# A change to a kernel

A Trainium2 kernel in raw Bass for eight cores. Each change is traced through the code before it is run; then its result is given, and at the end why.

## The inputs

The reference program's inputs, by name, type and shape, before any split over the cores:

~~~text
L0_attn_x: float32 [4, 4096, 1024]
L0_attn_ln1_w: float32 [1024]
L0_attn_ln1_b: float32 [1024]
L0_attn_qkv_w: float32 [3072, 1024]
L0_attn_qkv_b: float32 [3072]
L0_attn_proj_w: float32 [1024, 1024]
L0_attn_proj_b: float32 [1024]
L0_attn_ln2_w: float32 [1024]
L0_attn_ln2_b: float32 [1024]
L0_attn_fc1_w: float32 [4096, 1024]
L0_attn_fc1_b: float32 [4096]
L0_attn_fc2_w: float32 [1024, 4096]
L0_attn_fc2_b: float32 [1024]
L0_ffn_w1: float32 [8, 1024, 512]
L0_ffn_b1: float32 [8, 512]
L0_ffn_w2: float32 [8, 512, 1024]
L0_ffn_b2: float32 [8, 1024]
L0_ffn_centroids: float32 [8, 1024]
L0_ffn_w_route: float32 [8, 1024]
L0_c: float32 [4, 1024]
L0_wmod: float32 [1024, 6144]
~~~

## The kernel

This version passes the check below. Parts that the changes do not touch are left out, as marked.

~~~python
import numpy as np
import ml_dtypes
import concourse.bass as bass
import concourse.mybir as mybir
from concourse.bass_utils import run_bass_kernel_spmd
F32 = mybir.dt.float32
BF16 = mybir.dt.bfloat16
U32 = mybir.dt.uint32
AF = mybir.ActivationFunctionType
ALU = mybir.AluOpType
AX = mybir.AxisListType
ts = bass.ts
D = 1024
TOK = 128
NT_OWN = 16
# ... lines 16 to 19 left out
NEXP = 8
DEXP = 512
EPS = 1e-5
NT_A = 12
# ... lines 24 to 29 stand in the diff
class Sem:
    def __init__(self, h):
# ... lines 32 to 34 left out
    def bump(self, k=1):
        self.n += k
        return (self, k)
class Emitter:
# ... lines 39 to 42 left out
    def wait(self, eng, sem, val):
        if val > 0:
            self.on(eng, lambda e, s=sem.h, v=val: e.wait_ge(s, v))
    def op(self, eng, fn, inc=None):
        if inc is None:
            self.on(eng, fn)
        else:
            sem, k = inc
            self.on(eng, lambda e, f=fn, s=sem.h, kk=k: f(e).then_inc(s, kk))
class Arena:
    def __init__(self, nc, base, top):
        b0 = (base + 31) & ~31
        nbytes = ((top - b0) // 32) * 32
        big = nc.alloc_sbuf_tensor_at("arena", [128, nbytes], mybir.dt.uint8,
                                      offset=b0)
        self.views = {d: big.bitcast(d).ap() for d in (F32, BF16, U32)}
# ... lines 59 to 61 left out
    def alloc(self, name, shape, dtype):
        esz = 2 if dtype == BF16 else 4
        elems = int(np.prod(shape[1:]))
        off = (self.off + 31) & ~31
        assert off + elems * esz <= self.top, (
            f"SBUF arena overflow: {name} {elems * esz}B at {off}")
# ... lines 68 to 73 stand in the diff
        return nc.dram_tensor(name, list(shape), dtype, kind="ExternalInput").ap()
    x_ext = din("x_ext", [NT_EXT * TOK, D])
    wqkvT = din("wqkvT", [D, 3 * D])
    wprojT = din("wprojT", [D, D])
    wfc1T = din("wfc1T", [D, DFF])
    wfc2T = din("wfc2T", [DFF, D])
    w1_in = din("w1_in", [NEXP, D, DEXP])
    w2_in = din("w2_in", [NEXP, DEXP, D])
    wmod = din("wmod", [D, 6 * D])
    wrouteT = din("wrouteT", [D, NEXP])
    cent_in = din("cent_in", [NEXP, D])
    b2_in = din("b2_in", [NEXP, D])
    qkvb_fm = din("qkvb_fm", [128, 24])
    projb_row = din("projb_row", [1, D])
    fc1b_fm_in = din("fc1b_fm_in", [128, 32])
    fc2b_row = din("fc2b_row", [1, D])
    b1_row = din("b1_row", [1, NEXP * DEXP])
    ln1_fm = din("ln1_fm", [128, 16])
    ln2_fm = din("ln2_fm", [128, 16])
# ... lines 93 to 98 stand in the diff
    ident32_in = din("ident32_in", [128, 128])
    def scr(name, shape, dtype=F32):
        return nc.dram_tensor(name, list(shape), dtype, kind="Internal").ap()
    s_h = scr("s_h", [NT_OWN, TOK, D])
    s_x1 = scr("s_x1", [NT_OWN, TOK, D])
# ... lines 104 to 113 stand in the diff
    ones32 = sb("ones32", [1, 128], F32)
    ident_bf = sb("ident_bf", [128, 128], BF16)
    ident32 = sb("ident32", [128, 128], F32)
    b2_bf = sb("b2_bf", [NEXP, D], BF16)
# ... lines 118 to 121 left out
    def rs(i):
        return repl[:, i * D:(i + 1) * D]
    A = Arena(nc, nc.sbuf_base, nc.sbuf_top)
# ... lines 125 to 128 left out
    def bf(i):
        if i < 4:
            return pairs_ps[i // 2].ap()[:, (i % 2) * 512:(i % 2) * 512 + 512]
        return banks[i - 4].ap()
    def bb(i):
        if i < 4:
            return pairs_ps[i // 2].bitcast(BF16).ap()[
                :, (i % 2) * 1024:(i % 2) * 1024 + 1024]
        return banks[i - 4].bitcast(BF16).ap()
    E = Emitter()
    sem_stack = []
    def _alloc_sem(name):
        cm = nc.semaphore(name)
        h = cm.__enter__()
        sem_stack.append(cm)
# ... lines 144 to 152 left out
    def barrier():
        for eng in ENGS:
            E.op(eng, lambda e: e.drain(), inc=BAR.bump())
        tgt = BAR.n
        for eng in ENGS:
            E.wait(eng, BAR, tgt)
# ... lines 159 to 161 left out
    def need(eng, *toks):
        for tk in toks:
            if tk is None or had.get((eng, id(tk[0])), 0) >= tk[1]:
                continue
            had[(eng, id(tk[0]))] = tk[1]
            E.wait(eng, tk[0], tk[1])
    def run(eng, fn, *toks):
        need(eng, *toks)
        E.op(eng, fn, inc=ES[eng].bump())
        return (ES[eng], ES[eng].n)
# ... lines 172 to 174 left out
    def move(eng, dst, src, sem, *toks):
        need(eng, *toks)
        E.op(eng, lambda e: e.dma_start(dst, src), inc=sem.bump(16))
        return (sem, sem.n)
# ... lines 179 to 202 left out
    def v3(a, n):
        return a.rearrange("p (c w) -> p c w", c=n)
# ... lines 205 to 207 left out
    A.off = A.base
# ... lines 209 to 214 left out
    A.off = off_k
    wmod_a = A.alloc("wmod_a", [128, 8 * 2048], BF16)
    A.off = off_k2
# ... lines 218 to 224 left out
    A.off = off_h
# ... lines 226 to 228 left out
    A.off = off_p
    Pb = [A.alloc(f"Pb{i}", [128, 2 * WIN], BF16) for i in range(2)]
    pT = [A.alloc(f"pT{i}", [128, 2 * WIN], BF16) for i in range(2)]
    ao = A.alloc("ao", [128, D], BF16)
# ... lines 233 to 239 stand in the diff
    stx = [A.alloc(f"stx{i}", [128, 16], F32) for i in range(2)]
    sth = [A.alloc(f"sth{i}", [128, 16], F32) for i in range(2)]
# ... lines 242 to 245 left out
    cfm = A.alloc("cfm", [128, 8], F32)
    wr_st = A.alloc("wr_st", [128, 64], F32)
# ... lines 248 to 254 stand in the diff
    qT3 = v3(qT, 8)
    vR3 = v3(vR, 8)
    aT3 = [v3(a, 8) for a in aT]
    wm3 = v3(wmod_a, 8)
    cb3 = v3(cbc, 8)
# ... lines 260 to 262 left out
    dsem = {n: _alloc_sem(f"d_{n}") for n in (
# ... lines 264 to 266 left out
    T_c = move("sync", cfm[:, :], c_fm[:, :], dsem["c"])
    T_ln1 = move("sync", lnfm[:, :], ln1_fm[:, :], dsem["ln1"])
    T_qkbin = move("sync", qkb[:, :], qkvb_fm[:, :], dsem["qkb"])
    move("sync", ident_bf[:, :], ident_bf_in[:, :], dsem["id"])
    T_id = move("sync", ident32[:, :], ident32_in[:, :], dsem["id"])
    T_xl, T_a, T_hst, T_hrdy, T_tr = {}, {}, {}, {}, {}
    def load_x(e):
        T_xl[e] = move("sync", xr[e % 3][:, :], x_ext[ts(e, 128), :],
                       dsem[f"x{e % 3}"], T_a.get(e - 3), T_hst.get(e - 3))
# ... lines 276 to 278 left out
    move("sync", v3(wr_st, 8), wr_src, dsem["cen"])
    T_cen = move("sync", cent[:, :], cent_in[:, :], dsem["cen"])
    T_wm = [move("gpsimd", wm3[:, 2 * i:2 * i + 2, :],
                 wmod_s[:, 2 * i:2 * i + 2, 0:2048], dsem[f"wm{i}"])
# ... lines 283 to 285 left out
    for nm in ("K", "V", "Q"):
        T_w[nm] = move("gpsimd", wq3[:, :, COL[nm]:COL[nm] + 1024],
                       wqkv_s[:, :, COL[nm]:COL[nm] + 1024], dsem["w" + nm])
    T_wp = move("gpsimd", wp3, wproj_s, dsem["wP"])
    T_pb = move("gpsimd", projb_bf[0:1, :], projb_row[0:1, :], dsem["pb"])
    T_mk = move("gpsimd", mask_bf[0:1, :], maskrow[0:1, :], dsem["mk"])
    T_b2 = move("gpsimd", b2_bf[:, :], b2_in[:, :], dsem["b2"])
# ... lines 293 to 336 left out
    def ln_parts(e):
# ... lines 338 to 351 left out
        def p4():
            if 1 <= e <= 16:
                T_hst[e] = move("sync", s_h[e - 1, :, :], x[:, :],
                                dsem[f"sh{e % 3}"], T_hrdy[e])
# ... lines 356 to 378 left out
    def qk_unit(g, kind, m):
# ... lines 380 to 388 left out
        tk = mms(bf(FB[i])[:, 0:n],
                 [(wq3[:, k, c:c + 128], aT3[g % 2][:, k, lo * 128:hi * 128])
                  for k in range(8)], fdone[i], T_ws[kind],
                 *[T_aT[t0 + j] for j in range(lo, hi)])
        def evac():
            ring, dst = (8, qT3) if kind == "Q" else (12, kT3)
            p0 = ((t0 + lo) % ring) * 128
            fdone[i] = run("scalar", lambda en: en.activation(
                dst[:, m, p0:p0 + n], bf(FB[i])[:, 0:n], AF.Identity,
                bias=qkb[:, c // 128:c // 128 + 1],
                scale=QSCALE if kind == "Q" else 1.0), tk, T_wb[kind])
# ... lines 400 to 405 left out
        tk = mms(bf(FB[i])[:, :],
                 [(aT3[g % 2][:, k, ts(e % 4, 128)],
                   wq3[:, k, 2048 + n * 512:2048 + n * 512 + 512])
                  for k in range(8)], fdone[i], T_ws["V"], T_aT[e])
# ... lines 410 to 514 left out
    def proj_unit(e, n):
# ... lines 516 to 518 left out
        tk = mms(bf(FB[i])[:, :],
                 [(aoT[e % 2][:, ts(k, 128)], wp3[:, k, ts(n, 512)])
                  for k in range(8)]
                 + [(ones_bf[0:1, 0:128], c1_bf[0:1, ts(n, 512)])],
                 fdone[i], T_aoT[e], T_wp, T_c1)
        if n == 1:
            T_pj[e] = tk
        def evac():
# ... lines 527 to 529 left out
            if n == 1:
                T_x1st[t] = move("sync", s_x1[t, :, :], h2[t % 2][:, :],
                                 dsem[f"s1{t % 2}"], T_x1[t])
        return evac
    def load_h(t):
        T_h2l[t] = move("sync", h2[t % 2][:, :], s_h[t, :, :],
                        dsem[f"h{t % 2}"], T_hst[t + 1], T_x1st.get(t - 2))
# ... lines 537 to 562 left out
    tk = run("scalar", lambda e: e.activation(
        cssq[0:8, :], cent[0:8, :], AF.Square, accum_out=css[0:8, 0:1]), T_cen)
    tk = run("gpsimd", lambda e: e.tensor_scalar(
        css[0:8, 1:2], css[0:8, 0:1], 1e-24, None, ALU.max), tk)
    tk = run("gpsimd", lambda e: e.tensor_tensor(
        css[0:8, 0:1], css[0:8, 1:2], nhalf[0:8, :], ALU.pow), tk, T_nhalf)
    tk = run("vector", lambda e: e.tensor_scalar(
        cnorm_bf[0:8, :], cent[0:8, :], css[0:8, 0:1], None, ALU.mult), tk)
# ... lines 571 to 578 left out
    def load_mod(i):
        T_mld[i] = move("gpsimd", wq4, wmod_s[:, :, 2048 + 256 * i:2304 + 256 * i],
                        dsem["wq"], T_mq.get(i - 1))
    def clamp(g, tmp, tok):
        tk = run("vector", lambda e: e.scalar_tensor_tensor(
            tmp, g, -1.0, g, ALU.mult, ALU.max), tok)
        tk = run("vector", lambda e: e.tensor_scalar(
            tmp, tmp, 0.25, None, ALU.max), tk)
        tk = run("vector", lambda e: e.tensor_scalar(
            g, g, 0.0, 2.0, ALU.is_ge, ALU.mult), tk)
        return run("vector", lambda e: e.scalar_tensor_tensor(
            g, g, -1.0, tmp, ALU.add, ALU.mult), tk)
    def mod_unit(i):
# ... lines 592 to 600 left out
        def evac():
# ... lines 602 to 604 left out
            if j in (0, 3):
                tk = clamp(g, mrow[0:1, 256:512], tk)
# ... lines 607 to 621 stand in the diff
    lnq = []
    wins = {0: (1, 2, 14), 16: (2, 3, 30), 48: (3, 4, 30), 80: (4, None, 30)}
    left = 1
    first_q = 0
    for p in range(0, NP + 6):
# ... lines 627 to 644 left out
        if p % 8 == 2 and p // 8 < NT_OWN:
# ... lines 646 to 648 left out
        if 0 <= t < NT_OWN:
            k = (p - 10) % 8
            if k == 0:
                evs.append(ao_unit(t + 1))
            elif k in (1, 2):
# ... lines 654 to 661 stand in the diff
                if len(evs) == 2:
                    for ev in evs:
                        ev()
                    evs = []
                evs.append(queue.pop(0)())
# ... lines 667 to 669 left out
        for _ in range(nl):
# ... lines 671 to 677 left out
    for n in ("s10", "s11", "sh0", "sh1", "sh2", "mr", "z"):
        need("sync", (dsem[n], dsem[n].n))
    barrier()
    A.off = A.base
    lg_all = A.alloc("lg_all", [128, NT_OWN * 8], F32)
    mk_all = A.alloc("mk_all", [128, NT_OWN * 16], F32)
    vm_all = A.alloc("vm_all", [128, NT_OWN * 8], F32)
    idx_all = A.alloc("idx_all", [128, NT_OWN * 2], U32)
# ... lines 686 to 691 left out
    x1r = [A.alloc(f"x1r{i}", [128, D], F32) for i in range(4)]
    xres = [A.alloc(f"xres{i}", [128, D], F32) for i in range(2)]
# ... lines 694 to 700 stand in the diff
    fc2b_bf = A.alloc("fc2b_bf", [1, D], BF16)
    lnfm2 = A.alloc("lnfm2", [128, 16], F32)
# ... lines 703 to 707 left out
    mskb = A.alloc("mskb", [128, 8], BF16)
    rows = A.alloc("rows", [128, 8], F32)
# ... lines 710 to 715 stand in the diff
    wfc1_s = wfc1T.rearrange("(k p) f -> p k f", p=128)
# ... lines 717 to 723 stand in the diff
    CAP = (CAP_A, CAP_B)
    bound = {}
    def set_bounds(e):
        for h in range(2):
# ... lines 728 to 733 stand in the diff
    T_m1, T_res, T_s2, T_s2st, T_u, T_h2 = {}, {}, {}, {}, {}, {}
    T_h2st, T_sc2, T_h2t, T_h2e, T_sq, T_lg = {}, {}, {}, {}, {}, {}
    T_lgd, T_pos, T_posd, T_msk, T_idx, T_macc = {}, {}, {}, {}, {}, {}
    def load_x1(t):
        T_m1[t] = move("sync", x1r[t % 4][:, :], s_x1[t, :, :],
                       msem[f"x{t % 4}"], T_s2st.get(t - 4), T_u.get(t - 4))
    def load_res(t):
        T_res[t] = move("sync", xres[t % 2][:, :], x_ext[ts(t + 1, 128), :],
                        msem[f"r{t % 2}x"], T_s2.get(t - 2))
    load_x1(0)
    load_x1(1)
    T_ln2 = move("sync", lnfm2[:, :], ln2_fm[:, :], msem["ln"])
    T_fb = move("sync", fc1b_fm[:, :], fc1b_fm_in[:, :], msem["fb"])
    for t in (2, 3):
        load_x1(t)
    T_row = [move("sync", rs(i), wide(j), msem[f"r{i}"])
             for i, j in ((0, 2), (1, 1), (2, 0))]
# ... lines 751 to 756 stand in the diff
        T_f1[q] = move("gpsimd", wf1[:, :, ts(q, 512)], wfc1_s[:, :, ts(q, 512)],
                       msem[f"f1{q}"])
        T_f2[q] = move("gpsimd", wf2[:, ts(q, 4), :], wfc2_s[:, ts(q, 4), :],
                       msem[f"f2{q}"])
        if q == 3:
            T_f2b = move("gpsimd", fc2b_bf[0:1, :], fc2b_row[0:1, :],
                         msem["f2b"])
# ... lines 764 to 785 left out
        tk = {}
# ... lines 787 to 829 left out
    def take_out(g):
        for lt in range(2):
            t = 2 * g + lt
            for n in range(2):
                T_pa[(t, n)] = run("vector", lambda e, lt=lt, n=n, t=t:
                                   e.tensor_tensor(
                                       x1r[t % 4][:, ts(n, 512)],
                                       bf(4 + 2 * lt + n)[:, :],
                                       x1r[t % 4][:, ts(n, 512)], ALU.add),
                                   T_2o[t], T_zb[t])
    def out_parts(t):
        y, st, hb = x1r[t % 4], sty_[t % 2], h2b[t % 2]
        tk = {}
        def p1():
            tk["a"] = run("vector", lambda e: e.tensor_tensor(
                y[:, :], y[:, :], rs(2), ALU.mult), T_pa[(t, 1)], T_row[2])
        def p2():
# ... lines 847 to 854 stand in the diff
            tk["s"] = ln_stats(y, st, T_s2[t])
            tk["r"] = ln_rstd(st, st[:, 14:15], tk["s"])
        def p4():
            T_u[t] = run("vector", lambda e: e.scalar_tensor_tensor(
                rs(3), y[:, :], st[:, 12:13], rs(0), ALU.subtract, ALU.mult),
                tk["s"], T_row[0])
        def p5():
            T_h2[t] = run("vector", lambda e: e.scalar_tensor_tensor(
                hb[:, :], rs(3), st[:, 14:15], rs(1), ALU.mult, ALU.add),
                T_u[t], tk["r"], T_row[1], T_h2st.get(t - 2),
                *T_sc2.get(t - 2, ()), T_h2t.get(t - 2), T_sq.get(t - 2))
            T_h2st[t] = move("sync", s_h2[t, :, :], hb[:, :],
                             msem[f"sh{t % 2}"], T_h2[t])
            if t + 4 < NT_OWN:
                load_x1(t + 4)
        return [p1, p2, p3, p4, p5]
    def route_parts(t):
        hb, rn, h = h2b[t % 2], rin[t % 2], 0 if t < NT_A else 1
# ... lines 873 to 878 stand in the diff
                sqj[:, :], hb[:, :], AF.Square, accum_out=rn[:, 0:1]), T_h2[t],
                T_sq.get(t - 1))
            T_h2t[t] = transposes(bb(0), hb, 8, T_h2[t], bk0[0])
        def p2():
            bk0[0] = T_h2e[t] = run("vector", lambda e: e.tensor_copy(
                h2T[:, :], bb(0)[:, :]), T_h2t[t], T_lg.get(t - 1))
# ... lines 885 to 893 left out
        def p4():
            tk["r"] = run("vector", lambda e: e.tensor_scalar(
                rows[:, :], bf(1)[:, 0:8], rn[:, 2:3], None, ALU.mult),
                T_lg[t], tk["rn"])
            T_lgd[t] = run("vector", lambda e: e.tensor_tensor(
                lg, bf(1)[:, 8:16], rows[:, :], ALU.add), tk["r"])
            tk["v"] = run("vector", lambda e: e.max(vm, lg), T_lgd[t])
            tk["m1"] = run("vector", lambda e: e.tensor_scalar(
                mk[:, 0:8], lg, vm[:, 0:1], None, ALU.is_ge), tk["v"])
            T_msk[t] = run("vector", lambda e: e.tensor_scalar(
                mskb[:, :], lg, vm[:, 1:2], None, ALU.is_ge), tk["v"],
                T_pos.get(t - 1))
# ... lines 906 to 911 stand in the diff
                T_msk[t], T_tri, T_lgd[t])
            T_pos[t] = run("tensor", lambda e: e.matmul(
                bf(1)[:, 16:24], onesq[:, :], macc[h][:, :], start=False,
                stop=True), T_macc[h], T_onesq)
        def p6():
            run("vector", lambda e: e.tensor_scalar(
                past[:, :], bf(1)[:, 16:24], float(CAP[h]), 2 * FAR, ALU.is_ge,
                ALU.mult), T_pos[t])
            tk["w"] = T_posd[t] = run("vector", lambda e: e.tensor_tensor(
                rows[:, :], bf(1)[:, 16:24], base_c[:, ts(h, 8)], ALU.add),
                T_pos[t], T_bc, T_lgd[t])
            tk["w"] = run("vector", lambda e: e.tensor_tensor(
                rows[:, :], rows[:, :], past[:, :], ALU.add), tk["w"])
            T_macc[h] = run("vector", lambda e: e.tensor_tensor(
                macc[h][:, :], macc[h][:, :], mskb[:, :], ALU.add), T_pos[t])
            r = rows[:, :]
            r2 = bass.AP(r.tensor, r.offset, [[r.ap[0][0], 128], [0, 2], [1, 8]])
            tk["p"] = run("vector", lambda e: e.tensor_tensor(
                v3(prod, 2), v3(mk, 2), r2, ALU.mult), tk["w"], tk["m2"])
            tk["q"] = run("vector", lambda e: e.reduce_sum(
                pick[:, :], v3(prod, 2), axis=AX.X), tk["p"])
            tk["s"] = run("vector", lambda e: e.tensor_scalar(
                pick[:, :], pick[:, :], FAR, None, ALU.subtract), tk["q"])
# ... lines 935 to 948 stand in the diff
    for t in range(2):
        for f in prep_parts(t):
# ... lines 951 to 975 left out
    for n in ["sh0", "sh1"] + [f"s{i}" for i in range(4)]:
        need("sync", (msem[n], msem[n].n))
    for n in [f"g{i}" for i in range(4)]:
        need("gpsimd", (msem[n], msem[n].n))
    barrier()
    A.off = off_r
# ... lines 982 to 997 stand in the diff
    bad_bf = A.alloc("bad_bf", [128, 1], BF16)
    flag = A.alloc("flag", [1, 1], U32)
    w13 = v3(w1_bf, 64)
    w23 = v3(w2_bf, 32)
    xT3 = v3(xT, 8)
    hT3 = v3(hT, 4)
    w1_s = w1_in.rearrange("e (k p) f -> e p k f", p=128)
    w2_s = w2_in.rearrange("e (k p) f -> e p k f", p=128)
# ... lines 1006 to 1020 stand in the diff
        for j in range(-(-CAP[h] // 128)):
            TILES.append((i, j, e * CAP[h] + j * 128))
# ... lines 1023 to 1034 stand in the diff
    T_gb = move("sync", rs(0), wide(3), esem["gb"])
    for e_ in range(NEXP):
        c = ident_bf[0:8, e_:e_ + 1]
# ... lines 1038 to 1055 stand in the diff
        bad[:, 0:1], nsel[:, :], AX.X, ALU.max), tk)
    for h in range(2):
        tk = run("tensor", lambda e, h=h: e.matmul(
            bf(3)[:, ts(h, 8)], onesq[:, :], macc[h][:, :], start=True,
            stop=True))
    for h in range(2):
        tk2 = run("vector", lambda e, h=h: e.tensor_scalar(
            cnt[:, ts(h, 8)], bf(3)[:, ts(h, 8)], float(CAP[h]) - 1.0, None,
            ALU.subtract), tk)
    T_cnt = tk2
    tk = run("vector", lambda e: e.tensor_reduce(
        bad[:, 1:2], cnt[:, :], AX.X, ALU.max), tk2)
    tk = run("vector", lambda e: e.tensor_reduce(
        bad[:, 2:3], bad[:, 0:2], AX.X, ALU.max), tk, T_n)
    tk = run("vector", lambda e: e.tensor_scalar(
        bad_bf[:, :], bad[:, 2:3], 1.5, None, ALU.is_ge), tk)
    tk = run("tensor", lambda e: e.matmul(
        bf(3)[0:1, 16:17], bad_bf[:, :], onesq[:, 0:1], start=True, stop=True),
        tk)
    T_flag = run("vector", lambda e: e.tensor_copy(flag[0:1, :],
                                                   bf(3)[0:1, 16:17]), tk)
# ... lines 1077 to 1085 stand in the diff
        h, ex = ITEMS[i]
        w = CAP[h]
        nt = -(-w // 128)
        u = 4 * i + m
        T_f1[(i, m)] = mms(bf(2 + u % 2)[:, 0:w],
                           [(w13[:, ex * 8 + k, ts(m, 128)], xT3[:, k, 0:w])
                            for k in range(8)],
                           T_g.get(u - 2), T_e1[ex], T_flag,
                           *[T_xe[first[i] + j] for j in range(nt)])
        T_g[u] = run("scalar", lambda e: e.activation(
            hT3[:, m, 0:w], bf(2 + u % 2)[:, 0:w], AF.Gelu,
            bias=b1fm[:, 4 * ex + m:4 * ex + m + 1]), T_f1[(i, m)], T_b1,
            T_f2.get(first[i] - 1))
    def second_mm(n):
        i, j, r0 = TILES[n]
# ... lines 1101 to 1158 stand in the diff
        for n in nxt.get(i + 1, ()):
# ... lines 1160 to 1187 stand in the diff
    A.off = off_e
    hrow = [A.alloc(f"hrow{i}", [128, D], BF16) for i in range(2)]
# ... lines 1190 to 1193 left out
    b1r = A.alloc("b1r", [1, NEXP * DEXP], BF16)
    gx = [A.alloc(f"gx{i}", [128, 8 * NT_OWN], F32) for i in range(2)]
    gs = A.alloc("gs", [128, 2 * NT_OWN], F32)
    gTb = A.alloc("gTb", [8, NT_OWN * TOK], BF16)
    yd = A.alloc("yd", [128, D], F32)
    sd = A.alloc("sd", [128, D], F32)
    assert A.off <= off_f
    fsem = {n: _alloc_sem(f"f_{n}") for n in ("b1", "h0", "h1", "s", "o")}
    T_fb1 = move("gpsimd", b1r[0:1, :], b1_row[0:1, :], fsem["b1"])
# ... lines 1203 to 1208 stand in the diff
             tk)
    tk2 = run("vector", lambda e: e.tensor_tensor(m3, l3, over(v1), ALU.is_ge))
    tk = run("vector", lambda e: e.tensor_tensor(
        gx[0][:, :], gx[0][:, :], gx[1][:, :], ALU.mult), tk, tk2)
    tk = run("vector", lambda e: e.reduce_sum(gs[:, 0:16], x3, axis=AX.X), tk)
    tk = run("vector", lambda e: e.reciprocal(gs[:, 16:32], gs[:, 0:16]), tk)
    T_gd = run("vector", lambda e: e.tensor_tensor(
        x3, x3, over(gs[:, 16:32]), ALU.mult), tk)
    prev = None
    for t in range(NT_OWN):
        tk = run("tensor", lambda e, t=t: e.transpose(
            bf(0)[0:8, 0:128], gx[0][:, ts(t, 8)], ident32[:, :]), T_gd, prev)
# ... lines 1221 to 1223 left out
    f_t, f_e, f_o, f_ost, f_tt = {}, {}, {}, {}, {}
    tok_he = tok_g = tok_gt = tok_tt = tok_te = tok_y = None
    for t in range(NT_OWN):
        tk = move("sync", hrow[t % 2][:, :], s_h2[t, :, :], fsem[f"h{t % 2}"],
                  f_tt.get(t - 2))
        T_sd = move("sync", sd[:, :], s_s2[t, :, :], fsem["s"], f_ost.get(t - 1))
# ... lines 1230 to 1232 left out
        for ex in range(NEXP):
# ... lines 1234 to 1247 left out
            for nn in range(2):
                for k in range(4):
                    tk = run("tensor", lambda e, k=k, nn=nn, ex=ex: e.matmul(
                        bf(4 + nn)[:, :], tTd[:, ts(k, 128)],
                        w23[:, ex * 4 + k, ts(nn, 512)],
                        start=(ex == 0 and k == 0), stop=False), tok_te, tok_y)
            f_e[(t, ex)] = tk
        for nn in range(2):
            f_o[t] = run("tensor", lambda e, nn=nn, t=t: e.matmul(
                bf(4 + nn)[:, :], gTb[0:8, ts(t, 128)], b2_bf[0:8, ts(nn, 512)],
                start=False, stop=True))
        for nn in range(2):
            tok_y = run("vector", lambda e, nn=nn: e.tensor_tensor(
                yd[:, ts(nn, 512)], bf(4 + nn)[:, :], rs(0)[:, ts(nn, 512)],
# ... lines 1262 to 1268 stand in the diff
    def last_part(eng):
        need(eng, T_flag)
        def fn(e):
            reg = e.alloc_register(f"flag_{eng}")
            e.reg_load(reg, flag[0:1, 0:1])
            with e.If_ne(reg, 0):
                for f in general[eng]:
                    f(e)
        E.on(eng, fn)
    for eng in ENGS:
        last_part(eng)
# ... lines 1280 to 1285 stand in the diff
        "wqkvT": np.ascontiguousarray(np.asarray(inputs["L0_attn_qkv_w"], f32).T),
        "wprojT": np.ascontiguousarray(np.asarray(inputs["L0_attn_proj_w"], f32).T),
        "wfc1T": np.ascontiguousarray(np.asarray(inputs["L0_attn_fc1_w"], f32).T),
        "wfc2T": np.ascontiguousarray(np.asarray(inputs["L0_attn_fc2_w"], f32).T),
        "w1_in": np.ascontiguousarray(np.asarray(inputs["L0_ffn_w1"], f32)),
        "w2_in": np.ascontiguousarray(np.asarray(inputs["L0_ffn_w2"], f32)),
        "wmod": np.ascontiguousarray(np.asarray(inputs["L0_wmod"], f32)),
        "wrouteT": np.ascontiguousarray(
            np.asarray(inputs["L0_ffn_w_route"], f32).T),
        "cent_in": np.ascontiguousarray(
            np.asarray(inputs["L0_ffn_centroids"], f32)),
        "b2_in": np.ascontiguousarray(np.asarray(inputs["L0_ffn_b2"], f32)),
# ... lines 1298 to 1300 left out
        "fc1b_fm_in": np.ascontiguousarray(
            np.asarray(inputs["L0_attn_fc1_b"], f32).reshape(32, 128).T),
        "fc2b_row": np.asarray(inputs["L0_attn_fc2_b"], f32)[None, :].copy(),
        "b1_row": np.asarray(inputs["L0_ffn_b1"], f32).reshape(1, -1).copy(),
        "ln1_fm": np.ascontiguousarray(np.concatenate([
            np.asarray(inputs["L0_attn_ln1_w"], f32).reshape(8, 128),
            np.asarray(inputs["L0_attn_ln1_b"], f32).reshape(8, 128)]).T),
        "ln2_fm": np.ascontiguousarray(np.concatenate([
            np.asarray(inputs["L0_attn_ln2_w"], f32).reshape(8, 128),
            np.asarray(inputs["L0_attn_ln2_b"], f32).reshape(8, 128)]).T),
        "b1_fm_in": np.ascontiguousarray(
            np.asarray(inputs["L0_ffn_b1"], f32).reshape(32, 128).T),
        "tri_in": np.triu(np.ones((128, 128)), 1).astype(ml_dtypes.bfloat16),
# ... lines 1314 to 1319 stand in the diff
    in_maps = []
    for core in range(8):
        b = core // 2
        half = core % 2
        s0 = half * 2048
        ext = np.zeros((NT_EXT * TOK, D), f32)
# ... lines 1326 to 1346 left out
def kernel(**inputs):
    in_maps = _stage_inputs(inputs)
    nc = _get_program()
    res = run_bass_kernel_spmd(nc, in_maps, core_ids=list(range(8)))
    out = np.zeros((4, 4096, 1024), np.float32)
# ... lines 1352 to 1357 stand in the diff
~~~

## The check

Each version is built for the chip and then run in the instruction-level simulator with its race detector on. The run must end, and the outputs must be finite and agree with the reference within bounds. A version can fail by a data race, a semaphore race, a deadlock, NaN or inf, wrong values, a read of memory that it has not written, or a refusal by the build. The simulator fills memory that was never written with NaN and refuses most reads of bytes that still belong to an earlier tile.

## Change 1, to the kernel above

~~~diff
--- before.py
+++ after.py
@@ -24,6 +24,8 @@
 CAP_A = 512
 CAP_B = 192
 FAR = 1e6
+NT_ALL = NT_OWN + 4
+ROWW = D // 2 + 9
 INV_D = 1.0 / D
 QSCALE = 0.125
 ENGS = ("sync", "tensor", "vector", "scalar", "gpsimd")
@@ -68,6 +70,12 @@
         c0 = off // esz
         self.off = off + elems * esz
         return self.views[dtype][0:shape[0], c0:c0 + elems]
+    def again(self, a, dtype):
+        esz = 2 if a.dtype == BF16 else 4
+        to = 2 if dtype == BF16 else 4
+        c0 = a.offset % a.ap[0][0]
+        n = a.ap[1][1]
+        return self.views[dtype][0:a.ap[0][1], c0 * esz // to:(c0 + n) * esz // to]
 def build_program():
     nc = bass.Bass("TRN2", target_bir_lowering=False, detect_race_conditions=False)
     def din(name, shape, dtype=F32):
@@ -93,6 +101,9 @@
     b1_fm_in = din("b1_fm_in", [128, 32])
     tri_in = din("tri_in", [128, 128], BF16)
     base_in = din("base_in", [128, 16])
+    tid_in = din("tid_in", [128, 16])
+    spare_a = din("spare_a", [NEXP * CAP_A, 9], U32)
+    spare_b = din("spare_b", [NEXP * CAP_B + 64, 9], U32)
     c_fm = din("c_fm", [128, 8])
     maskrow = din("maskrow", [1, 2 * WIN])
     ident_bf_in = din("ident_bf_in", [128, 128], BF16)
@@ -104,10 +115,9 @@
     s_s2 = scr("s_s2", [NT_OWN, TOK, D])
     s_modrow = scr("s_modrow", [1, 4 * D])
     s_h2 = scr("s_h2", [NT_OWN, TOK, D], BF16)
-    s_xs = [scr("s_xsa", [NEXP * CAP_A, D], BF16),
-            scr("s_xsb", [NEXP * CAP_B + 64, D], BF16)]
-    s_ys = [scr("s_ysa", [NEXP * CAP_A, D]), scr("s_ysb", [NEXP * CAP_B, D])]
-    y_out = nc.dram_tensor("y", [NT_OWN, TOK, D], F32, kind="ExternalOutput").ap()
+    s_xs = [scr("s_xsa", [NEXP * CAP_A, ROWW], U32),
+            scr("s_xsb", [NEXP * CAP_B + 64, ROWW], U32)]
+    y_out = nc.dram_tensor("y", [NT_ALL * TOK, D], F32, kind="ExternalOutput").ap()
     def sb(name, shape, dtype):
         return nc.alloc_sbuf_tensor(name, list(shape), dtype).ap()
     ones_bf = sb("ones_bf", [1, 128], BF16)
@@ -233,7 +243,7 @@
     aoT = [A.alloc(f"aoT{i}", [128, D], BF16) for i in range(2)]
     mask_bf = A.alloc("mask_bf", [1, 2 * WIN], BF16)
     c1_bf = A.alloc("c1_bf", [1, D], BF16)
-    projb_bf = A.alloc("projb_bf", [1, D], BF16)
+    projb_bf = aoT[0][0:1, :]
     ssum = [A.alloc(f"ssum{i}", [128, HEADS], F32) for i in range(2)]
     rrec = [A.alloc(f"rrec{i}", [128, HEADS], F32) for i in range(2)]
     nmax = [A.alloc(f"nmax{i}", [128, 2], F32) for i in range(2)]
@@ -248,7 +258,7 @@
     css = A.alloc("css", [8, 2], F32)
     wmod_q = A.alloc("wmod_q", [128, 8 * 256], BF16)
     mrow = A.alloc("mrow", [1, 2 * 256], F32)
-    zrow = A.alloc("zrow", [128, 256], BF16)
+    zrow = A.alloc("zrow", [128, ROWW], U32)
     wq3 = v3(wqkv_bf, 8)
     wp3 = v3(wproj_bf, 8)
     kT3 = v3(kT, 8)
@@ -607,15 +617,30 @@
             T_mrow[i] = move("sync", s_modrow[0:1, ts(i, 256)], g, dsem["mr"], tk)
         return evac
     load_mod(0)
-    T_z = run("vector", lambda e: e.memset(zrow[:, :], 0.0))
-    zr = zrow[:, :]
-    def zero(i):
-        x = s_xs[i // 8]
-        x = x.rearrange("r (a b) -> (r a) b", b=256).rearrange(
-            "(p n) b -> p n b", p=128)
-        n, i = (16, i) if i < 8 else (25, i - 8)
-        src = bass.AP(zr.tensor, zr.offset, [[zr.ap[0][0], 128], [0, n], [1, 256]])
-        move("scalar", x[:, ts(i, n), :], src, dsem["z"], T_z)
+    T_z = run("vector", lambda e: e.memset(A.again(zrow, F32)[:, :], 0.0))
+    T_zero = []
+    def fill(i):
+        if i < 6:
+            x = s_xs[0] if i < 4 else s_xs[1]
+            n, np_ = (8, 128) if i < 4 else (25, 32)
+            k = i if i < 4 else i - 4
+            x = x[k * n * np_:(k + 1) * n * np_, :].rearrange(
+                "(p n) c -> p n c", n=n)
+            zr = zrow[0:np_, :]
+            src = bass.AP(zr.tensor, zr.offset,
+                          [[zr.ap[0][0], np_], [0, n], [1, ROWW]])
+        else:
+            k = i - 6
+            x = y_out[(NT_OWN + 2 * k) * 128:(NT_OWN + 2 * k + 2) * 128, :]
+            x = x.rearrange("(p n) (a c) -> p (n a) c", n=2, a=2)
+            zr = A.again(zrow, F32)
+            src = bass.AP(zr.tensor, zr.offset,
+                          [[zr.ap[0][0], 128], [0, 4], [1, D // 2]])
+        T_zero.append(move("scalar", x, src, dsem["z"], T_z))
+        if i == 7:
+            for h in range(2):
+                move("scalar", s_xs[h][:, D // 2:ROWW], (spare_a, spare_b)[h][:, :],
+                     dsem["z"], *T_zero)
     s_pair(0)
     softmax_pair(0)
     queue = []
@@ -654,8 +679,8 @@
                 evs.append(proj_unit(t + 1, k - 1))
         if p % 8 == 4 and p < NP:
             evs.append(mod_unit(p // 8))
-        if p % 8 == 6 and p // 8 < 10:
-            zero(p // 8)
+        if p % 8 == 6 and p // 8 < 8:
+            fill(p // 8)
         nu = -(-len(queue) // max(1, left))
         for _ in range(min(nu, 2)):
             if queue:
@@ -694,7 +719,9 @@
     zb = A.alloc("zb", [128, D], BF16)
     zT = [A.alloc(f"zT{i}", [128, 8 * 256], BF16) for i in range(2)]
     tT = [A.alloc(f"tT{i}", [128, 256], BF16) for i in range(4)]
-    h2b = [A.alloc(f"h2b{i}", [128, D], BF16) for i in range(2)]
+    h2u = [A.alloc(f"h2u{i}", [128, ROWW], U32) for i in range(2)]
+    h2b = [A.again(h, BF16)[:, 0:D] for h in h2u]
+    h2tail = [A.again(h, F32)[:, D // 2:ROWW] for h in h2u]
     h2T = A.alloc("h2T", [128, D], BF16)
     sqj = A.alloc("sqj", [128, D], BF16)
     fc1b_fm = A.alloc("fc1b_fm", [128, 32], F32)
@@ -710,6 +737,8 @@
     past = A.alloc("past", [128, 8], F32)
     prod = A.alloc("prod", [128, 16], F32)
     pick = A.alloc("pick", [128, 2], F32)
+    tid = A.alloc("tid", [128, NT_OWN], F32)
+    garg = [A.alloc(f"garg{i}", [128, 16], F32) for i in range(2)]
     wf1 = v3(wfc1_bf, 8)
     wf2 = v3(wfc2_bf, 32)
     zT3 = [v3(z, 8) for z in zT]
@@ -717,7 +746,7 @@
     wfc2_s = wfc2T.rearrange("(k p) f -> p k f", p=128)
     msem = {n: _alloc_sem(f"m_{n}") for n in (
         [f"f1{i}" for i in range(8)] + [f"f2{i}" for i in range(8)]
-        + ["fb", "f2b", "ln", "tr", "bc", "r0", "r1", "r2"]
+        + ["fb", "f2b", "ln", "tr", "bc", "ti", "r0", "r1", "r2"]
         + [f"x{i}" for i in range(4)] + [f"r{i}x" for i in range(2)]
         + [f"s{i}" for i in range(4)] + ["sh0", "sh1"]
         + [f"g{i}" for i in range(4)])}
@@ -728,6 +757,9 @@
             reg = e.alloc_register(f"bound{h}")
             e.reg_mov(reg, NEXP * CAP[h] - 1)
             bound[h] = e.snap(reg)
+        reg = e.alloc_register("bound2")
+        e.reg_mov(reg, NT_ALL * TOK - 1)
+        bound[2] = e.snap(reg)
     E.on("gpsimd", set_bounds)
     def wide(j):
         return bass.AP(s_modrow.tensor, j * D, [[0, 128], [1, D]])
@@ -751,6 +783,7 @@
     for t in (0, 1):
         load_res(t)
     T_tri = move("sync", tri[:, :], tri_in[:, :], msem["tr"])
+    T_ti = move("sync", tid[:, :], tid_in[:, :], msem["ti"])
     T_bc = move("sync", base_c[:, :], base_in[:, :], msem["bc"])
     T_f1, T_f2 = {}, {}
     for q in range(8):
@@ -847,8 +880,9 @@
             T_s2[t] = run("vector", lambda e: e.tensor_tensor(
                 y[:, :], y[:, :], xres[t % 2][:, :], ALU.add), tk["a"],
                 T_res[t])
-            T_s2st[t] = move("sync", s_s2[t, :, :], y[:, :], msem[f"s{t % 4}"],
-                             T_s2[t])
+            move("sync", s_s2[t, :, :], y[:, :], msem[f"s{t % 4}"], T_s2[t])
+            T_s2st[t] = move("sync", y_out[ts(t, 128), :], y[:, :],
+                             msem[f"s{t % 4}"], T_s2[t])
             if t + 2 < NT_OWN:
                 load_res(t + 2)
         def p3():
@@ -873,6 +907,7 @@
         lg = lg_all[:, ts(t, 8)]
         vm = vm_all[:, ts(t, 8)]
         mk = mk_all[:, ts(t, 16)]
+        ga, tail = garg[t % 2], h2tail[t % 2]
         tk = {}
         def p1():
             T_sq[t] = run("scalar", lambda e: e.activation(
@@ -906,6 +941,15 @@
             tk["m2"] = run("vector", lambda e: e.tensor_tensor(
                 mk[:, 8:16], mskb[:, :], mk[:, 0:8], ALU.subtract),
                 tk["m1"], T_msk[t])
+            tk["gs"] = run("vector", lambda e: e.tensor_tensor(
+                ga[:, 8:9], vm[:, 0:1], vm[:, 1:2], ALU.add), tk["v"])
+            gs = ga[:, 8:9]
+            tk["ga"] = run("vector", lambda e: e.scalar_tensor_tensor(
+                ga[:, 0:8], lg, 2.0, bass.AP(gs.tensor, gs.offset,
+                                             [[gs.ap[0][0], 128], [0, 8]]),
+                ALU.mult, ALU.subtract), tk["gs"])
+            tk["th"] = run("scalar", lambda e: e.activation(
+                ga[:, 0:8], ga[:, 0:8], AF.Tanh, scale=0.5), tk["ga"])
         def p5():
             quiet("tensor", lambda e: e.matmul(
                 bf(1)[:, 16:24], tri[:, :], mskb[:, :], start=True, stop=False),
@@ -935,14 +979,19 @@
             T_idx[t] = run("vector", lambda e: e.scalar_tensor_tensor(
                 idx_all[:, ts(t, 2)], pick[:, :], -1.0, pick[:, :], ALU.mult,
                 ALU.max), tk["s"])
+            tk["g1"] = run("vector", lambda e: e.tensor_scalar(
+                tail[:, 1:9], ga[:, 0:8], 0.5, 0.5, ALU.mult, ALU.add),
+                tk["th"], *T_sc2.get(t - 2, ()))
+            tk["g2"] = run("vector", lambda e: e.tensor_copy(
+                tail[:, 0:1], tid[:, t:t + 1]), T_ti)
             T_sc2[t] = []
             for j in range(2):
-                need("gpsimd", T_idx[t], T_h2[t])
+                need("gpsimd", T_idx[t], T_h2[t], tk["g2"])
                 sem = msem[f"g{2 * (t % 2) + j}"]
                 E.op("gpsimd", lambda e, j=j: e.indirect_dma_start(
                     s_xs[h][:, :], bass.IndirectOffsetOnAxis(
                         ap=idx_all[:, 2 * t + j:2 * t + j + 1], axis=0),
-                    hb[:, :], None, bounds_check=bound[h],
+                    h2u[t % 2][:, :], None, bounds_check=bound[h],
                     oob_is_err=False), inc=sem.bump(16))
                 T_sc2[t].append((sem, sem.n))
         return [p1, p2, p3, p4, p5, p6]
@@ -982,16 +1031,17 @@
     w1_bf = A.alloc("w1_bf", [128, NEXP * 8 * DEXP], BF16)
     w2_bf = A.alloc("w2_bf", [128, NEXP * 4 * D], BF16)
     off_e = A.off
-    xs = [A.alloc(f"xs{i}", [128, D], BF16) for i in range(8)]
+    xsu = [A.alloc(f"xs{i}", [128, ROWW], U32) for i in range(8)]
+    xs = [A.again(x, BF16)[:, 0:D] for x in xsu]
+    xtail = [A.again(x, F32)[:, D // 2:ROWW] for x in xsu]
     xT = A.alloc("xT", [128, 8 * 512], BF16)
     hT = A.alloc("hT", [128, 4 * 512], BF16)
-    yo = [A.alloc(f"yo{i}", [128, D], F32) for i in range(3)]
-    g1b = [A.alloc(f"g1b{i}", [128, D], F32) for i in range(2)]
+    yo = [A.alloc(f"yo{i}", [128, D], F32) for i in range(5)]
     off_f = A.off
-    g2b = [A.alloc("g2b", [128, D], F32), rs(3)]
     sel_bf = A.alloc("sel_bf", [8, 8 * 128], BF16)
     b1fm = A.alloc("b1fm", [128, 32], F32)
-    gt = A.alloc("gt", [128, 3 * NT_OWN], F32)
+    gate = A.alloc("gate", [128, 16], F32)
+    place = A.alloc("place", [128, 16], U32)
     nsel = A.alloc("nsel", [128, 32], F32)
     cnt = A.alloc("cnt", [128, 16], F32)
     bad = A.alloc("bad", [128, 4], F32)
@@ -1006,15 +1056,11 @@
     esem = {n: _alloc_sem(f"e_{n}") for n in (
         [f"w1{i}" for i in range(8)] + [f"w2{i}" for i in range(8)]
         + ["b1", "gb"] + [f"xs{i}" for i in range(8)]
-        + [f"yo{i}" for i in range(3)] + [f"ga{i}" for i in range(2)]
-        + [f"gb{i}" for i in range(2)] + [f"s{i}" for i in range(2)]
-        + [f"o{i}" for i in range(2)])}
+        + [f"yo{i}" for i in range(5)])}
     T_e1, T_e2 = {}, {}
     for e_ in range(NEXP):
         T_e1[e_] = move("gpsimd", w13[:, ts(e_, 8), :], w1_s[e_], esem[f"w1{e_}"])
         T_e2[e_] = move("gpsimd", w23[:, ts(e_, 4), :], w2_s[e_], esem[f"w2{e_}"])
-    for g in g1b + g2b:
-        T_g0 = run("gpsimd", lambda e, g=g: e.memset(g[:, :], 0.0))
     ITEMS = [(h, e) for h in range(2) for e in range(NEXP)]
     TILES = []
     for i, (h, e) in enumerate(ITEMS):
@@ -1023,12 +1069,13 @@
     first = {}
     for n, (i, j, r0) in enumerate(TILES):
         first.setdefault(i, n)
-    T_xsl, T_xt, T_xe, T_f1, T_g, T_f2, T_fa, T_fv, T_yst = (
-        {}, {}, {}, {}, {}, {}, {}, {}, {})
+    T_xsl, T_xt, T_xe, T_f1, T_g, T_f2, T_fv, T_add, T_gate, T_place = (
+        {}, {}, {}, {}, {}, {}, {}, {}, {}, {})
     def load_xs(n):
         i, j, r0 = TILES[n]
-        T_xsl[n] = move("sync", xs[n % 8][:, :], s_xs[ITEMS[i][0]][r0:r0 + 128, :],
-                        esem[f"xs{n % 8}"], T_xt.get(n - 8))
+        T_xsl[n] = move("sync", xsu[n % 8][:, :], s_xs[ITEMS[i][0]][r0:r0 + 128, :],
+                        esem[f"xs{n % 8}"], T_xt.get(n - 8), T_gate.get(n - 8),
+                        T_place.get(n - 8))
     for n in range(8):
         load_xs(n)
     T_b1 = move("sync", b1fm[:, :], b1_fm_in[:, :], esem["b1"])
@@ -1038,18 +1085,6 @@
         T_sel = run("vector", lambda e, e_=e_, c=c: e.tensor_copy(
             sel_bf[0:8, ts(e_, 128)],
             bass.AP(c.tensor, c.offset, [[c.ap[0][0], 8], [0, 128]])))
-    va = vm_all[:, :]
-    v0 = bass.AP(va.tensor, va.offset, [[va.ap[0][0], 128], [8, 16]])
-    v1 = bass.AP(va.tensor, va.offset + 1, [[va.ap[0][0], 128], [8, 16]])
-    tk = run("vector", lambda e: e.tensor_tensor(
-        gt[:, 32:48], v1, v0, ALU.subtract))
-    tk = T_gx = run("scalar", lambda e: e.activation(
-        gt[:, 16:32], gt[:, 32:48], AF.Exp), tk)
-    tk = run("vector", lambda e: e.tensor_scalar(
-        gt[:, 32:48], gt[:, 16:32], 1.0, None, ALU.add), tk)
-    tk = run("vector", lambda e: e.reciprocal(gt[:, 0:16], gt[:, 32:48]), tk)
-    T_gt = run("vector", lambda e: e.tensor_tensor(
-        gt[:, 16:32], gt[:, 16:32], gt[:, 0:16], ALU.mult), tk)
     tk = run("vector", lambda e: e.reduce_sum(nsel[:, :], v3(mk_all, 32),
                                               axis=AX.X))
     T_n = run("vector", lambda e: e.tensor_reduce(
@@ -1077,9 +1112,15 @@
     def turn(n):
         i, j, r0 = TILES[n]
         T_xt[n] = transposes(bb(n % 2), xs[n % 8], 8, T_xsl[n], T_xe.get(n - 2))
-        T_xe[n] = run("vector", lambda e: e.tensor_copy(
-            xT3[:, :, ts(j, 128)], v3(bb(n % 2), 8)), T_xt[n],
+        T_xe[n] = run("scalar", lambda e: e.activation(
+            xT3[:, :, ts(j, 128)], v3(bb(n % 2), 8), AF.Copy), T_xt[n],
             T_f1.get((i - 1, 3)))
+        ex, s = ITEMS[i][1], n % 16
+        T_gate[n] = run("vector", lambda e: e.tensor_copy(
+            gate[:, s:s + 1], xtail[n % 8][:, 1 + ex:2 + ex]), T_xsl[n],
+            T_fv.get(n - 16))
+        T_place[n] = run("gpsimd", lambda e: e.tensor_copy(
+            place[:, s:s + 1], xtail[n % 8][:, 0:1]), T_xsl[n], T_add.get(n - 16))
         if n + 8 < len(TILES):
             load_xs(n + 8)
     def first_mm(i, m):
@@ -1101,58 +1142,31 @@
         h, ex = ITEMS[i]
         w = min(128, CAP[h] - j * 128)
         b = 4 + 2 * (n % 2)
+        s = n % 16
         for nn in range(2):
             T_f2[n] = mms(bf(b + nn)[0:w, :],
                           [(hT3[:, m, j * 128:j * 128 + w],
                             w23[:, ex * 4 + m, ts(nn, 512)]) for m in range(4)]
                           + [(sel_bf[0:8, ex * 128:ex * 128 + w],
                               b2_bf[0:8, ts(nn, 512)])],
-                          T_fa.get(n - 2), T_fv.get(n - 2), T_g[4 * i + 3],
-                          T_e2[ex], T_sel)
-            if nn == 0:
-                T_fa[n] = run("scalar", lambda e: e.activation(
-                    yo[n % 3][0:w, 0:512], bf(b)[0:w, :], AF.Copy), T_f2[n],
-                    T_yst.get(n - 3))
-            else:
-                T_fv[n] = run("vector", lambda e: e.tensor_copy(
-                    yo[n % 3][0:w, 512:1024], bf(b + 1)[0:w, :]), T_f2[n],
-                    T_yst.get(n - 3))
-        T_yst[n] = move("sync", s_ys[h][r0:r0 + w, :], yo[n % 3][0:w, :],
-                        esem[f"yo{n % 3}"], T_fa[n], T_fv[n])
-    T_ga, T_gb2, T_s2l, T_o, T_ost, T_a1, T_a2 = {}, {}, {}, {}, {}, {}, {}
-    s2b = [rs(1), rs(2)]
-    def fetch(t):
-        h = 0 if t < NT_A else 1
-        lastn = (len(TILES) if h else first[8]) - 1
-        stores = [T_yst[lastn - k] for k in range(3)]
-        for j, (buf, sem, into) in enumerate(((g1b, "ga", T_ga), (g2b, "gb", T_gb2))):
-            need("gpsimd", *stores, T_a2.get(t - 2), T_o.get(t - 2), T_g0)
-            s = esem[f"{sem}{t % 2}"]
-            E.op("gpsimd", lambda e, j=j, buf=buf: e.indirect_dma_start(
-                buf[t % 2][:, :], None, s_ys[h][:, :], bass.IndirectOffsetOnAxis(
-                    ap=idx_all[:, 2 * t + j:2 * t + j + 1], axis=0),
-                bounds_check=bound[h], oob_is_err=False),
-                inc=s.bump(16))
-            into[t] = (s, s.n)
-        T_s2l[t] = move("sync", s2b[t % 2], s_s2[t, :, :], esem[f"s{t % 2}"],
-                        T_ost.get(t - 2))
-    def combine(t):
-        a, b, s = g1b[t % 2], g2b[t % 2], s2b[t % 2]
-        T_a1[t] = run("scalar", lambda e: e.activation(
-            a[:, :], a[:, :], AF.Copy, scale=gt[:, t:t + 1]), T_ga[t], T_gt)
-        T_a2[t] = run("vector", lambda e: e.scalar_tensor_tensor(
-            a[:, :], b[:, :], gt[:, 16 + t:17 + t], a[:, :], ALU.mult, ALU.add),
-            T_a1[t], T_gb2[t])
-        tk = run("vector", lambda e: e.tensor_tensor(
-            a[:, :], a[:, :], rs(0), ALU.mult), T_a2[t], T_gb)
-        T_o[t] = run("vector", lambda e: e.tensor_tensor(
-            s, a[:, :], s, ALU.add), tk, T_s2l[t])
-        T_ost[t] = move("sync", y_out[t, :, :], s, esem[f"o{t % 2}"], T_o[t])
+                          T_fv.get(n - 2), T_g[4 * i + 3], T_e2[ex], T_sel)
+            T_fv[n] = run("vector", lambda e, nn=nn: e.scalar_tensor_tensor(
+                yo[n % 5][0:w, ts(nn, 512)], bf(b + nn)[0:w, :],
+                gate[0:w, s:s + 1], rs(0)[0:w, ts(nn, 512)], ALU.mult, ALU.mult),
+                T_f2[n], T_add.get(n - 5), T_gate[n], T_gb)
+        before = [T_add[k] for k in nxt.get(i - 1, ())]
+        need("gpsimd", T_fv[n], T_place[n], *before)
+        sem = esem[f"yo{n % 5}"]
+        E.op("gpsimd", lambda e: e.indirect_dma_start(
+            y_out[:, :], bass.IndirectOffsetOnAxis(
+                ap=place[0:w, s:s + 1], axis=0),
+            yo[n % 5][0:w, :], None, bounds_check=bound[2], oob_is_err=True,
+            compute_op=ALU.add), inc=sem.bump(16))
+        T_add[n] = (sem, sem.n)
     NI = len(ITEMS)
     nxt = {i: [n for n, x in enumerate(TILES) if x[0] == i] for i in range(NI)}
     for n in nxt[0]:
         turn(n)
-    done_t = 0
     for i in range(NI):
         for m in range(4):
             first_mm(i, m)
@@ -1160,28 +1174,8 @@
             turn(n)
         for n in nxt[i]:
             second_mm(n)
-        if i == 8:
-            fetch(0)
-            fetch(1)
-        if i >= 9:
-            for _ in range(2):
-                if done_t < NT_A:
-                    combine(done_t)
-                    if done_t + 2 < NT_A:
-                        fetch(done_t + 2)
-                    done_t += 1
-    for t in range(done_t, NT_A):
-        combine(t)
-        if t + 2 < NT_A:
-            fetch(t + 2)
-    fetch(NT_A)
-    fetch(NT_A + 1)
-    for t in range(NT_A, NT_OWN):
-        combine(t)
-        if t + 2 < NT_OWN:
-            fetch(t + 2)
-    for i in range(2):
-        need("sync", (esem[f"o{i}"], esem[f"o{i}"].n))
+    for i in range(5):
+        need("gpsimd", (esem[f"yo{i}"], esem[f"yo{i}"].n))
     usual = E.streams
     E.streams = {e: [] for e in ENGS}
     barrier()
@@ -1203,6 +1197,9 @@
     def over(a):
         return bass.AP(a.tensor, a.offset, [[a.ap[0][0], 128], [a.ap[1][0], 16],
                                             [0, 8]])
+    va = vm_all[:, :]
+    v0 = bass.AP(va.tensor, va.offset, [[va.ap[0][0], 128], [8, 16]])
+    v1 = bass.AP(va.tensor, va.offset + 1, [[va.ap[0][0], 128], [8, 16]])
     l3, x3, m3 = v3(lg_all, 16), v3(gx[0], 16), v3(gx[1], 16)
     tk = run("vector", lambda e: e.tensor_tensor(x3, l3, over(v0), ALU.subtract))
     tk = run("scalar", lambda e: e.activation(gx[0][:, :], gx[0][:, :], AF.Exp),
@@ -1262,7 +1259,7 @@
                 ALU.mult), f_o[t], f_ost.get(t - 1))
         tk = run("vector", lambda e: e.tensor_tensor(
             yd[:, :], yd[:, :], sd[:, :], ALU.add), tok_y, T_sd)
-        f_ost[t] = move("sync", y_out[t, :, :], yd[:, :], fsem["o"], tk)
+        f_ost[t] = move("sync", y_out[ts(t, 128), :], yd[:, :], fsem["o"], tk)
     need("sync", f_ost[NT_OWN - 1])
     general = E.streams
     E.streams = usual
@@ -1280,6 +1277,10 @@
     return finalize()
 def _stage_inputs(inputs):
     f32 = np.float32
+    def spare(n, cap):
+        out = np.zeros((n, 9), f32)
+        out[:, 0] = NT_OWN * TOK + np.arange(n) % cap
+        return out.view(np.uint32)
     x = np.asarray(inputs["L0_attn_x"], f32)
     c = np.asarray(inputs["L0_c"], f32)
     shared = {
@@ -1314,6 +1315,9 @@
         "base_in": np.tile(np.concatenate([
             np.arange(8) * CAP_A, np.arange(8) * CAP_B]).astype(f32) + FAR,
             (128, 1)),
+        "tid_in": (np.arange(128)[:, None] + 128 * np.arange(16)).astype(f32),
+        "spare_a": spare(NEXP * CAP_A, CAP_A),
+        "spare_b": spare(NEXP * CAP_B + 64, CAP_B),
         "ident_bf_in": np.eye(128, dtype=ml_dtypes.bfloat16),
         "ident32_in": np.eye(128, dtype=f32),
     }
@@ -1352,6 +1356,6 @@
     for core in range(8):
         b = core // 2
         half = core % 2
-        y = np.asarray(res.results[core]["y"]).reshape(2048, 1024)
+        y = np.asarray(res.results[core]["y"]).reshape(-1, 1024)[:2048]
         out[b, half * 2048:(half + 1) * 2048] = y
     return out
~~~

### Trace

1. Inventory, in diff order.
- `NT_ALL` = 20, `ROWW` = 521. `Arena.again` gives a second dtype view of the same bytes.
- New inputs: `tid_in`, `spare_a` [4096, 9], `spare_b` [1600, 9]. `s_xs` rows become 521 words, `s_ys` goes, and `y_out` is [2560, 1024].
- `projb_bf` moves into `aoT[0]`; `zrow` becomes 521 words.
- `zero` becomes `fill` with eight calls (p = 6, 14, ..., 62), all on `dsem["z"]`, plus two tail copies.
- `h2u`/`h2tail`, `tid`, `garg`, semaphore `ti` and `bound[2]` are added, and `h2b` becomes a view of `h2u`. `y_out` receives the residual on `msem s`.
- Routing computes gates with Tanh and writes nine tail words; the scatter sends `h2u`.
- The expert part has `xsu`, `gate`, `place` and five `yo`. Combination becomes accumulate-scatter on `yo0..4`; gather and combine are removed.
- The general path defines `v0`/`v1` itself, and the host stages the new inputs.

2. `again`: for a U32 view at word c0, the BF16 view starts at 2*c0 and is 1042 wide, cut to 1024. The F32 tail is words 512 to 520, nine columns. These match `ROWW`, and allocations start on 32-byte boundaries.

3. Space. Phase one gains 2084 - 512 bytes for `zrow` and loses 2048 for `projb_bf`. The expert part trades two `g1b` for two `yo` at 4096 each, drops one `g2b`, and adds 36 bytes per `xs` before alignment. Growth is small.

4. Does `aoT[0]` get overwritten before the projection bias is read? `T_pb` loads it early, and the lines producing `T_c1` are left out. `proj_unit` makes the tensor engine wait on `T_c1` before its bias product. Calls begin with e = 1 (`ao_unit(t + 1)`, t = 0), which uses `aoT[1]`; e = 2 is the first visible use of slot 0. Its transposes queue behind the projection of e = 1, after the `T_c1` wait. Nothing printed shows an early overwrite.

5. `fill` shapes. For i = 0..3, 8*128 = 1024 rows each cover 4096. For i = 4, 5, 25*32 = 800 rows each cover 1600. For i = 6, 7, 256 rows of `y_out` each cover rows 2048 to 2559; destination [128, 4, 512] matches the stepped source. The memset precedes every read through `T_z`.

6. `fill` counts. Each call appends `(dsem["z"], 16*(i+1))`, so after i = 7 `T_zero` holds 16, 32, ..., 128. Each `move("scalar", x, src, dsem["z"], T_z)` waits only on the vector memset; no zeroing DMA waits for its predecessor. At i = 7 the first tail copy passes `*T_zero` to `need`. That loop skips a token only when `had` already has its value or more, so the ascending order emits eight waits: `z >= 16`, `z >= 32`, through `z >= 128`.

7. Can different increments meet `z >= 16`? All eight DMAs were issued before that wait without a semaphore wait between them. The Trainium skill's DMA page says completion is not FIFO per issuing engine and that increments from two in-flight DMAs sharing a semaphore can fill one another's count. Sixteen increments may mix DMA 0 with DMA 1, and 112 may include some from DMA 7. Seven of the eight waits have this property. Only 128 requires every zeroing DMA.

8. Does a line remove the ambiguity? For the increments of these eight DMAs the scalar queue gives issue order only. The 128 wait makes the tail-copy data safe, because both copies follow it, but the seven smaller waits remain instructions in the stream. The final sync wait uses the total, 160, which is unambiguous. Neighbouring semaphores behave differently: `load_x` on `x{e%3}` waits for `T_a.get(e - 3)`, a use of the former load, and `id` has two moves with only the last token kept. A semaphore race therefore stands at the partial z waits.

9. Residual stores: two DMAs share `msem s{t%4}`, but `T_s2st` is the second total, 32 on the first use. `load_x1(t+4)` waits for it before that slot's next stores. This count closes.

10. Gate arithmetic: `2*lg - (v0 + v1)` is v0 - v1 for the top expert and its negative for the second. Half tanh of half that value plus 0.5 is the two-way softmax. `tk["g1"]` waits for Tanh and `T_sc2.get(t - 2)`. The scatter waits for `tk["g2"]`, the later vector token, so all nine words are covered.

11. Expert loads: `load_xs(n+8)` waits for `T_xt`, `T_gate` and `T_place` of n. Slot reuse at n = 8 and at the last tile has all three readers. The last B tile starts at 7*192 + 128 = 1472 and ends at 1600, inside `s_xs[1]`. The pool copy to `place` is SBUF to SBUF, so it does not touch PSUM.

12. Do two accumulations hit one row together? Tiles within an expert carry different tokens or distinct spare rows, `arange(n) % cap`. Across experts, `before = [T_add[k] for k in nxt.get(i - 1, ())]` waits for all prior-item adds, and the chain reaches older items. Item 0 starts after the barrier that follows the residual-store waits. Each `yo` semaphore has one outstanding add, since `T_fv[n]` waits for `T_add.get(n - 5)`.

13. PSUM and progress: both output banks are now read by vector, and `T_fv.get(n - 2)` is the later read. Scalar now copies `bb(n % 2)`, with transposes waiting on `T_xe.get(n - 2)`. `place` for n waits on an add sixteen tiles earlier, already queued on gpsimd. No cycle appears. Empty slots have zero rows and gate zero, so they add finite zeros to rows 2048 and up.

14. The removed combine waits guarded buffers that the expert part no longer uses, except `rs(0)`, whose `T_gb` wait now stands in `second_mm`; final gpsimd waits cover all five `yo` totals before the general path.

15. Weighing: the one fault found is the run of partial waits on `z` in `fill(7)`. It is present whatever the timing, because the increments have no ordering. It precedes the accumulation phase, whose riskiest access is closed by `before`. The uncertainty is whether increments from one issuing queue are treated as ordered. The forecast is a semaphore race.

Verdict before the run: it fails with a semaphore race (chance of passing: 36 in 100).

### Result

The version failed with a semaphore race.

~~~text
SemaphoreRace: Activation (I-17547) waits for semaphore $133 d_z >= 16, which can be met by Activation (I-17164) (incremented it to 16) and also by Activation (I-17546) (incremented it to 128): on hardware the wait may pass after either.
~~~

## Trying a fix

Step 7 found it: Activation's I-17547 is the `d_z >= 16` wait that `*T_zero` emits in `fill(7)`. I-17164 is likely the first zeroing DMA and I-17546 the eighth, unordered between them. Both tail copies need only the full 128; `T_zero[-1]` supplies it.

~~~diff
--- before.py
+++ after.py
@@ -641,5 +641,5 @@
             for h in range(2):
                 move("scalar", s_xs[h][:, D // 2:ROWW], (spare_a, spare_b)[h][:, :],
-                     dsem["z"], *T_zero)
+                     dsem["z"], T_zero[-1])
     s_pair(0)
     softmax_pair(0)
~~~

Eight fills give exactly 8 * 16 = 128, so the single wait needs every increment. The tail copies add their 32 only after it, and the final sync wait still asks for 160. Both tail copies remain behind all the zeroing writes. The count brings no new risk. What remains is a second fault that this one hid, in the gate words, the indirect accumulation into `y_out` or the moved buffers; the printed waits there appear closed. Chance of passing: 80 in 100.

The patched version passed the check.

The run confirms that no other fault stands in the check's way; the patched version was not run on a chip. The patch drops seven partial waits and keeps the wait for 128, which the failing version executes too, so both copies are ordered as before: it only quiets the check. It gives up no overlap and no part of the change. Passing `*T_zero[::-1]` would likewise emit one wait, through `had`.

## Why change 1 failed

An increment that a wait did not count is safe if it is ordered after the wait, or after the increments that the wait counted; here it is neither. The Trainium skill's DMA page gives the ground: completion is not FIFO per issuing engine. Before the change, the visible wait on `dsem["z"]` was the final sync one for the whole total. Only the checker objects to the failing program. On a chip: not run.

The trace in hindsight. The forecast was right. Steps 6 to 8 decided it: ascending tokens, eight emitted waits, no order between the increments. The last B tile, 1472 to 1600, also holds. One clause of step 7 is too wide: the `fill` calls lie eight turns of the `p` loop apart, and scalar work between them, such as the evacuation in `qk_unit`, waits on other semaphores; no wait shown there is on `d_z`, so its conclusion holds. Step 3's "Growth is small" is loose: on its own numbers phase one (1572 bytes more, 2048 less) and the expert part (288 more, 4096 less) both shrink. Step 4 rested on left-out lines for `T_c1`, and step 3 formed no full space total; the patched version keeps both changes, so `projb_bf` in `aoT[0]` and the space are settled for the check. Its pass also agrees with the conclusions of steps 11 to 13. Step 15's doubt, whether increments from one queue count as ordered, is answered: the checker treats them as unordered. The run showed no second fault.

To carry over. When several DMAs in flight increment one semaphore and a later access needs all of them, check that only the full total is waited for: a list of ascending tokens passed to a `need`-style helper emits partial waits, which the checker refuses even if the last wait is sufficient.
